# A change to a kernel

A Trainium2 kernel in raw Bass. Each change is traced through the code before it is run; then its result is given, and at the end why.

## The inputs

The reference program's inputs, by name, type and shape:

~~~text
L0_attn_x: float32 [16, 512, 128]
L0_attn_gate_w: float32 [8, 128]
L0_attn_q_w: float32 [128, 128]
L0_attn_k_w: float32 [8, 128, 128]
L0_attn_v_w: float32 [8, 128, 128]
L0_attn_fmq1_w: float32 [16, 16]
L0_attn_fmq2_w: float32 [16, 16]
L0_attn_fmk1_w: float32 [16, 16]
L0_attn_fmk2_w: float32 [16, 16]
L0_attn_norm_w: float32 [16]
L0_attn_o_w: float32 [128, 128]
L0_ffn_lin0_w: float32 [128, 128]
L0_ffn_lin0_b: float32 [128]
L0_ffn_swi1_w1: float32 [128, 128]
L0_ffn_swi1_b1: float32 [128]
L0_ffn_swi1_w2: float32 [128, 128]
L0_ffn_swi1_b2: float32 [128]
L0_ffn_gate_w: float32 [8, 128]
L0_ffn_exp_w1: float32 [8, 128, 128]
L0_ffn_exp_w3: float32 [8, 128, 128]
L0_ffn_exp_w2: float32 [8, 128, 128]
L0_ffn_sh_w1: float32 [128, 256]
L0_ffn_sh_w3: float32 [128, 256]
L0_ffn_sh_w2: float32 [256, 128]
L0_ffn_lin1_w: float32 [128, 128]
L0_ffn_lin1_b: float32 [128]
L0_ffn_swi2_w1: float32 [128, 128]
L0_ffn_swi2_b1: float32 [128]
L0_ffn_swi2_w2: float32 [128, 128]
L0_ffn_swi2_b2: float32 [128]
L0_c: float32 [16, 128]
L0_wmod: float32 [128, 768]
~~~

## The kernel

This version passes the check below. Parts that the changes do not touch are left out, as marked.

~~~python
from contextlib import ExitStack
import concourse.bass as bass
from concourse import mybir
ALU = mybir.AluOpType
ACT = mybir.ActivationFunctionType
AX = mybir.AxisListType
F32 = mybir.dt.float32
F32R = mybir.dt.float32r
BF16 = mybir.dt.bfloat16
U32 = mybir.dt.uint32
I32 = mybir.dt.int32
P = 128
D = 128
NB = 16
S = 512
NT = S // P
TILES = NB * NT
E = 8
TOPA = 2
TOPF = 4
CAP = 256
H = 8
DK = 16
ROW = 2 * D
KV = 3 * P
SUPER = (4, 4, 4, 4)
BLOCKS = tuple(-(-(NT * TOPA * n + E - 1) // 4) * 4 for n in SUPER)
NS = len(SUPER)
B0 = tuple(sum(SUPER[:s]) for s in range(NS + 1))
C0 = tuple(sum(BLOCKS[:s]) for s in range(NS + 1))
# ... lines 31 to 35 left out
LOW = -1.0e30
# ... lines 37 to 42 left out
def adaln_block(nc, x, gate_wT, q_w, k_w, v_wT, fmT, norm_c, o_wT, lin0, lin0_b, s1w1, s1b1, s1w2, s1b2, fgateT,
                ew1, ew3, ew2, shw1, shw3, shw2, lin1, lin1_b, s2w1, s2b1, s2w2, s2b2, cT, wmod, out):
    ctx = ExitStack()
    with ctx:
        def sb(name, shape, dt=F32):
            return ctx.enter_context(nc.sbuf_tensor(name, shape, dt))
        def sem(name):
            return ctx.enter_context(nc.semaphore(name))
# ... lines 51 to 53 left out
        bank = [ctx.enter_context(nc.psum_tensor(f"bank{i}", [P, 512], F32)) for i in range(4)]
        wide = ctx.enter_context(nc.psum_tensor("wide", [P, 4, 512], F32))
        bank += [wide[:, i, :] for i in range(4)]
        PASSES = ((0, 0), (1, 0), (0, 1))
# ... lines 58 to 64 stand in the diff
        column = sb("column", [P, P])
        eslot = sb("eslot", [P, E])
        mods = sb("mods", [P, 6, NB])
        gF = sb("gF", [P, E])
        mat = sb("mat", [P, 6, P])
        bias = sb("bias", [P, 6])
# ... lines 71 to 73 left out
        wslot = sb("wslot", [P, TILES, TOPA])
# ... lines 75 to 81 left out
        def pb(name, shape, dt=F32):
            return pa.enter_context(nc.sbuf_tensor(name, shape, dt))
        kvw = pb("kvw", [P, E * KV])
        kvv = kvw[:, :].rearrange("p (e c) -> p e c", c=KV)
        oT = pb("oT", [P, P])
        gA = pb("gA", [P, E])
        pp = ExitStack()
        def kept(name, shape, dt=F32):
            return pp.enter_context(nc.sbuf_tensor(name, shape, dt))
        gst = kept("gst", [P, 2, NT * TOPA, D])
        NV = NT * H + NT
        var = kept("var", [P, NV])
# ... lines 94 to 96 left out
        work = kept("work", [P, 4, S])
# ... lines 98 to 100 left out
        RT = 4 * NT
        choice = kept("choice", [P, 5, RT, E])
        left, one, equal, picked, ex = (choice[:, i, :, :] for i in range(5))
        top = kept("top", [P, RT])
# ... lines 105 to 108 left out
        tw = [gst[:, i // 2, 4 * (i % 2):4 * (i % 2) + 4, :].rearrange("p a (t e) -> p (a t) e", e=E) for i in range(4)]
# ... lines 110 to 113 left out
        counts = spare[:, 640:640 + 3 * P].rearrange("p (s e t) -> p s e t", s=3, e=E)
# ... lines 115 to 119 left out
        steps128 = tiny[:, 608:608 + NT * max(SUPER)]
        before = wq[:, :, :, :].rearrange("p b e i -> p (b e i)")[:, 0:E * E].rearrange("p (e f) -> p e f", e=E)
# ... lines 122 to 127 stand in the diff
            return ph.enter_context(nc.sbuf_tensor(name, shape, dt))
        zero = early("zero", [P, 1, ZW])
        fm = early("fm", [P, 4, P])
        kw_raw = early("kw_raw", [P, E, P])
        wmod_s = early("wmod_s", [P, 6 * P])
# ... lines 133 to 163 stand in the diff
        s_mask = sem("masks_made")
        s_zero = sem("zero_made")
        s_z = [sem(f"rows_zeroed{s}") for s in range(NS)]
        s_silu = sem("c_silu")
        s_mod = sem("mod_product")
        s_fold = sem("kq_folded")
# ... lines 170 to 178 left out
        s_qp = sem("q_products")
        s_q1 = sem("q1_copied")
        s_qf = sem("q_features")
        s_lgp = sem("logit_products")
        s_hb = sem("h_turned")
        s_hqh = sem("h_rows_kept")
        s_lg = sem("logits_kept")
        s_qb = sem("q_turned")
        s_hqq = sem("q_rows_kept")
        s_e0 = sem("exponent_in")
        s_e1 = sem("exponent_out")
# ... lines 190 to 201 stand in the diff
        s_lc = sem("linear_turned_copied")
        s_lp = sem("linear_products")
        w1s, w3s, w2s = (hq[:, t:t + (E + SH) // 2, :].rearrange("p t (a c) -> p (t a) c", c=P)
                         for t in range(TILES - 3 * (E + SH) // 2, TILES, (E + SH) // 2))
        s_routed = sem("tiles_routed")
# ... lines 207 to 217 left out
        def norm_stats(dve, link, mean, stats, var, t):
            link(dve.tensor_tensor(mean, stats[:, :, 1], stats[:, :, 4], ALU.add))
            link(dve.tensor_scalar(mean, mean, 0.5, None, ALU.mult))
            link(dve.tensor_tensor(t, stats[:, :, 1], stats[:, :, 4], ALU.subtract))
            link(dve.tensor_tensor(t, t, t, ALU.mult))
# ... lines 223 to 236 stand in the diff
            tiles = tiles_of(B0[s0], B0[s1])
            return [v[:, tiles, :] for v in (tw[0], tw[1], tw[3], tw[2], selp, lg)] + [v[:, tiles] for v in ta]
        count = [0]
        def chained(dve, ins):
# ... lines 241 to 246 stand in the diff
            many = s1 - s0
            chained(dve, dve.tensor_copy(pos.rearrange("p (s t) e -> p s (t e)", s=many), ps[:, :, 0:size * E]))
            chained(dve, dve.tensor_copy(upto.rearrange("p (s t) e -> p s (t e)", s=many),
                                         ps[:, :, size * E:2 * size * E]))
        def bases(dve, s0, s1, part):
            one, two, upto, t, prod, pos, m, kept, row = views(s0, s1)
            size = NT * SUPER[0]
            many, sub = s1 - s0, slice(s0, s1)
            us = upto.rearrange("p (s t) e -> p s t e", s=many)
            ps = pos.rearrange("p (s t) e -> p s t e", s=many)
            cn, sf, nk, ba = counts[:, 0:many], shift[:, 0:many], nblk[:, sub, :], base[:, sub, :]
            if part == 0:
                chained(dve, dve.tensor_tensor(cn, us[:, :, size - 1, :].unsqueeze(3).to_broadcast([P, many, E, size]),
                                               steps128[:, :].unsqueeze(1).unsqueeze(1)
                                               .to_broadcast([P, many, E, size]), ALU.is_gt))
                chained(dve, dve.tensor_reduce(nk, cn, AX.X, ALU.add))
            else:
                chained(dve, dve.tensor_tensor(sf, before[:, :, :].unsqueeze(1).to_broadcast([P, many, E, E]),
                                               nk.unsqueeze(2).to_broadcast([P, many, E, E]), ALU.mult))
                chained(dve, dve.tensor_reduce(ba, sf, AX.X, ALU.add))
                chained(dve, dve.tensor_scalar(ba, ba, float(P), None, ALU.mult))
                chained(dve, dve.tensor_tensor(ps, ps, ba.unsqueeze(2).to_broadcast([P, many, size, E]), ALU.add))
        def indices(dve, s0, s1, s):
            one, two, upto, t, prod, pos, m, kept, row = views(s0, s1)
            chained(dve, dve.tensor_tensor(prod, (one, two)[s], pos, ALU.mult))
            chained(dve, dve.tensor_reduce(row, prod, AX.X, ALU.add))
            chained(dve, dve.tensor_copy(idxs[:, tiles_of(B0[s0], B0[s1]), s], row))
        def segments(dve, s0, s1, part):
            one, two, upto, t, prod, pos, m, kept, row = views(s0, s1)
            many, nb, size, sub = s1 - s0, SUPER[0], NT * SUPER[0], slice(s0, s1)
            se, sg, lm = segend[:, sub], segbeg[:, sub], limit[:, sub]
            if part == 0:
                for s in range(s0, s1):
                    ub = upto[:, size * (s - s0):size * (s - s0 + 1), :].rearrange("p (b i) e -> p b i e", i=NT)
                    chained(dve, dve.tensor_tensor(segend[:, s], ub[:, :, NT - 1, :],
                                                   base[:, s, :].unsqueeze(1).to_broadcast([P, nb, E]), ALU.add))
            elif part == 1:
                chained(dve, dve.tensor_scalar(lm, se, -float(CAP), None, ALU.add))
                chained(dve, dve.tensor_tensor(prod.rearrange("p (b i) e -> p b i e", i=NT),
                                               pos.rearrange("p (b i) e -> p b i e", i=NT),
                                               lm.rearrange("p s b e -> p (s b) e").unsqueeze(2)
                                               .to_broadcast([P, many * nb, NT, E]), ALU.is_ge))
            else:
                chained(dve, dve.tensor_copy(sg[:, :, 0, :], base[:, sub, :]))
                chained(dve, dve.tensor_copy(sg[:, :, 1:nb, :], se[:, :, 0:nb - 1, :]))
        def table(dve, s, part):
# ... lines 293 to 324 left out
            else:
                ps = bank[3][:, 3 * P:3 * P + nk] if s else bank[2][:, 0:nk]
                dve.wait_ge(s_last, s + 1)
                chained(dve, dve.tensor_tensor(erel[:, C0[s] + 1:C0[s + 1]], ps[:, 0:nk - 1],
                                               first[:, C0[s] + 1:C0[s + 1]], ALU.subtract))
# ... lines 330 to 358 stand in the diff
            for n in range(4):
                sp.dma_start(x_all[:, n * q:(n + 1) * q, :], xv[:, n * q:(n + 1) * q, :]).then_inc(s_x[n], 16)
                if n == 0:
                    for dst, src in ((cT_s[:, :], cT), (wmod_s[:, :], wmod), (q_raw[:, :], q_w),
                                     (fm[:, :, :], fmT.rearrange("f k c -> k f c")), (gA[:, :], gate_wT),
                                     (normc[:, :], norm_c), (kw_raw[:, :, :], k_w.rearrange("e k c -> k e c"))):
                        sp.dma_start(dst, src).then_inc(s_w0, 16)
            def zero_rows(s):
                zr = BLOCKS[s] * ROW // ZW
# ... lines 368 to 375 stand in the diff
                sp.dma_start(bias[:, n:n + 1], src).then_inc(s_wts, 16)
            for dst, src in ((oT[:, :], o_wT), (gF[:, :], fgateT), (kvv[:, :, P:2 * P], v_wT.rearrange("e c k -> c e k")),
# ... lines 378 to 380 left out
                             (w1s[:, E:E + SH, :], shw1.rearrange("d (s h) -> d s h", s=SH)),
# ... lines 382 to 388 stand in the diff
        def routing_gpsimd(pool):
            made = [0]
            def link(ins):
                made[0] += 1
                ins.then_inc(s_mask, 1)
                pool.wait_ge(s_mask, made[0])
            pool.memset(zero[:, :, :], 0.0).then_inc(s_zero, 1)
# ... lines 396 to 402 stand in the diff
                                    pattern=[[-DK, H], [0, DK]], channel_multiplier=1))
            link(pool.affine_select(out=hv, in_=hv, compare_op=ALU.is_ge, fill=0.0, base=DK - 1,
# ... lines 405 to 427 left out
            link(pool.memset(ones[:, :], 1.0))
# ... lines 429 to 434 stand in the diff
                                   ALU.subtract).then_inc(s_wl, 1)
            pool.wait_ge(s_z[0], 16)
            pool.wait_ge(s_hqh, SUPER[0])
            pool.wait_ge(s_hqq, SUPER[0])
            pool.wait_ge(s_routed, 1)
# ... lines 440 to 450 stand in the diff
            act.wait_ge(s_w0, 16 * NW0)
            act.activation(cT_s[:, :], cT_s[:, :], ACT.Silu).then_inc(s_silu, 1)
            act.wait_ge(s_fold, 1)
            act.activation(q1T[:, :], bank[6][:, 0:P], ACT.Copy).then_inc(s_wcopy, 1)
            act.activation(q2T[:, :], bank[6][:, P:2 * P], ACT.Copy).then_inc(s_wcopy, 1)
            for e in range(E):
                act.wait_ge(s_fold, 2 + e)
                act.activation(kvv[:, e, 0:P], bank[e % 4][:, 0:P], ACT.Copy)
                act.activation(kvv[:, e, 2 * P:3 * P], bank[e % 4][:, P:2 * P], ACT.Copy).then_inc(s_wcopy, 1)
            def deviation(n, lo, hi):
# ... lines 461 to 471 stand in the diff
                    act.wait_ge(s_xT, i + 1)
                    act.activation(hT[:, u, :], bank[0][:, :], ACT.Identity, bias=mods[:, 0, bass.ds(i, 1)],
# ... lines 474 to 482 left out
                if at:
                    act.wait_ge(s_qb, i)
                    act.activation(hq[:, bass.ds((i - 1) * NT, NT), D:ROW],
                                   bank[7][:, :].rearrange("p (i d) -> p i d", d=D), ACT.Copy).then_inc(s_hqq, 1)
            def split_weights():
                act.wait_ge(s_wts, 16 * NW1)
# ... lines 489 to 512 stand in the diff
            for j in range(6):
                mm = pe.matmul(bank[7][:, j * NB:(j + 1) * NB], wmod_s[:, j * P:(j + 1) * P], cT_s[:, :],
                               start=True, stop=True)
            mm.then_inc(s_mod, 1)
            pe.wait_ge(s_bd, 1)
            mm = pe.matmul(bank[6][:, 0:2 * P], q_raw[:, :], fm[:, 0:2, :].rearrange("p f c -> p (f c)"),
# ... lines 519 to 528 left out
            def step(i, u, at):
# ... lines 530 to 548 left out
                if at < NB:
# ... lines 550 to 552 left out
                    pe.matmul(bank[3 + 2 * u][:, :], q2T[:, :], hT[:, u, :], start=True,
# ... lines 554 to 560 stand in the diff
                    for k in range(NT):
# ... lines 562 to 597 stand in the diff
            def stats_of(b):
                if b % QUARTER == 0:
                    dve.wait_ge(s_x[b // QUARTER], 16)
                for t in range(NT * b, NT * b + NT):
                    dve.bn_stats(stats[:, t, :], x_all[:, t, :]).then_inc(s_ch, 1)
                count[0] += NT
            def norm_of(n, lo, hi):
                tiles = tiles_of(lo, hi)
                dve.wait_ge(s_ch, count[0])
                norm_stats(dve, link, mean[:, tiles], stats[:, tiles, :], ta[0][:, tiles], ta[2][:, tiles])
                dve.sem_inc(s_var, 1)
                dve.wait_ge(s_sq, n)
                newton(dve, link, ta[1][:, tiles], ta[0][:, tiles], rstd[:, tiles], ta[2][:, tiles])
            def bound_gates():
                for j in (2, 5):
                    link(dve.tensor_scalar(sgn[:, :], mods[:, j, :], 0.0, 2.0, ALU.is_ge, ALU.mult))
                    link(dve.tensor_scalar(sgn[:, :], sgn[:, :], -1.0, None, ALU.add))
                    link(dve.tensor_tensor(mods[:, j, :], mods[:, j, :], sgn[:, :], ALU.mult))
                    link(dve.tensor_scalar(mods[:, j, :], mods[:, j, :], 0.25, None, ALU.max))
                    link(dve.tensor_tensor(mods[:, j, :], mods[:, j, :], sgn[:, :], ALU.mult))
            for b in range(QUARTER):
                stats_of(b)
            dve.wait_ge(s_mask, MASKS)
            dve.wait_ge(s_w0, 16 * NW0)
# ... lines 622 to 635 stand in the diff
                    t = b * NT + k
                    ins = dve.tensor_scalar(xh[:, u, k, :], x_all[:, t, :], mean[:, bass.ds(t, 1)],
                                            rstd[:, bass.ds(t, 1)], ALU.subtract, ALU.mult)
                ins.then_inc(s_xh, 1)
            def step(i, u, at):
                if at < NB - 1:
                    normalise(i + 1, 1 - u)
                if at:
                    dve.wait_ge(s_lgp, i)
                    dve.tensor_copy(lg[:, bass.ds((i - 1) * NT, NT), :],
                                    bank[1][:, 0:NT * E].rearrange("p (i e) -> p i e", e=E)).then_inc(s_lg, 1)
                if at < NB:
                    dve.wait_ge(s_q1, i + 1)
# ... lines 649 to 690 stand in the diff
                elif i == COUNT + 1:
                    bases(dve, 0, 1, 0)
                    bases(dve, 0, 1, 1)
# ... lines 694 to 724 stand in the diff
        s_g = [sem("rows_gathered0"), sem("rows_gathered1")]
# ... lines 726 to 758 left out
        def at(step, slot, batches=NB):
# ... lines 760 to 766 left out
        def post_pool(pool, slot):
            for k in range(NT * TOPA):
                b = at(max(k // 2, k - 2) - GATHER, slot)
                if b is not None:
                    u, s = b % 2, sum(b >= x for x in B0[1:])
                    if k == 0:
                        for i in range(2):
# ... lines 774 to 779 stand in the diff
                                            bounds_check=BLOCKS[s] * P - 1, oob_is_err=False).then_inc(s_g[u], 16)
# ... lines 781 to 788 left out
        def post_copies(act, slot):
# ... lines 790 to 798 left out
            if b is not None:
                act.wait_ge(s_fT, b + 1)
                act.activation(jh[:, :], bank[3][:, :], ACT.Identity, bias=mods[:, 3, b:b + 1],
                               scale=mods[:, 4, b:b + 1]).then_inc(s_fh, 1)
# ... lines 803 to 808 stand in the diff
# ... lines 809 to 811 left out
                act.activation(wrow[:, :, :], bank[3][0:E * NT, :].rearrange("q (b t) -> q b t", t=P),
                               ACT.Copy).then_inc(s_wc, 1)
        def post_act(act, slot):
            for half in range(2):
# ... lines 816 to 822 stand in the diff
                    ins.then_inc(s_gw, 1)
# ... lines 824 to 840 left out
        def post_pe(pe, slot):
# ... lines 842 to 872 left out
# ... lines 873 to 878 stand in the diff
# ... lines 879 to 922 left out
                def link(n, ins):
                    ins.then_inc(s_nc, 1)
                    dve.wait_ge(s_nc, CHAIN * b + n)
# ... lines 926 to 941 left out
                def link(n, ins):
                    ins.then_inc(s_rk, 1)
                    dve.wait_ge(s_rk, ROUTE * r + n)
# ... lines 945 to 1024 left out
        def load_weights(sp, b):
            if b % 4 == 0:
                sp.wait_ge(s_cw, 16 * (b // 4 + 1))
            sp.dma_start(rows_of(1 - b % 2, 0, E),
                         cw[b].unsqueeze(0).to_broadcast([P, E * NT, P])).then_inc(s_cb[b % 2], 16)
        ph = ExitStack()
# ... lines 1031 to 1040 stand in the diff
        assert NT * B0[1] >= 16
        oTs = tb("oTs", [P, 2 * P])
        ob = tb("ob", [P, 2, 2, D])
        s_ld = [sem(f"rows_loaded{i}") for i in range(3)]
        s_t = sem("rows_turned")
# ... lines 1046 to 1052 stand in the diff
        s_kx = sem("k_heads_split")
# ... lines 1054 to 1066 left out
            return 0 <= n < NBK
# ... lines 1068 to 1080 stand in the diff
            for n in ITERATIONS:
# ... lines 1082 to 1113 left out
        def attention_scalar(act):
# ... lines 1115 to 1151 left out
            def output_rows(g):
                act.wait_ge(s_ot, g + 1)
                act.wait_ge(s_kt, min(g + 3, PAIRS))
                if g >= 2:
# ... lines 1156 to 1164 stand in the diff
                    keep_outputs(h)
# ... lines 1166 to 1171 left out
                if odd and here(h + 2):
# ... lines 1173 to 1178 stand in the diff
            place = [pe.alloc_register(f"expert{i}") for i in range(4)]
            def turn(g):
# ... lines 1181 to 1215 left out
            def scores(n):
# ... lines 1217 to 1220 left out
                for par in range(2):
                    for p in range(4):
                        r = slice(32 * p, 32 * p + 32)
                        mm = pe.matmul(wide[:, p, par * P:(par + 1) * P], kx[r, n // 2 % 2, par, a * P:(a + 1) * P],
                                       turned[r, n // 2 % 3, 1, a, :], start=True, stop=True)
                mm.then_inc(s_s, 1)
            def last_ends(n):
                for s in range(1, NS):
                    if n == TABLE[s] + 8:
# ... lines 1230 to 1236 stand in the diff
                for step, semaphore in ((0, s_onc), (1, s_yc), (2, s_x2), (9, s_fh), (13, s_sg),
# ... lines 1238 to 1268 left out
            for n in ITERATIONS:
# ... lines 1270 to 1283 left out
                    turn_k(h + 2)
# ... lines 1285 to 1290 stand in the diff
        def attention_vector(dve):
# ... lines 1292 to 1320 left out
            def mask_q(n):
# ... lines 1322 to 1324 left out
                dve.scalar_tensor_tensor(out=qm[:, n % 4, :], in0=column[:, :], scalar=erel[:, n:n + 1],
# ... lines 1326 to 1335 stand in the diff
                if is_block(n + 1):
# ... lines 1337 to 1365 left out
        RING = 3
# ... lines 1367 to 1584 left out
~~~

## The check

Each version is built for the chip and then run in the instruction-level simulator with its race detector on. The run must end, and the outputs must be finite and agree with the reference within bounds. A version can fail by a data race, a semaphore race, a deadlock, NaN or inf, wrong values, a read of memory that it has not written, or a refusal by the build. The simulator fills memory that was never written with NaN and refuses most reads of bytes that still belong to an earlier tile. The race detector takes semaphore waits and drains, with what follows from them, as order. Queue order serves between TensorE's matmuls and transposes, except in the row-tile case below; on another engine it does not order a compute instruction's write after an earlier compute instruction's read, whatever the distance. It also counts as data races, when nothing orders them, two engines on one PSUM bank and 32-partition quadrant, reads included; two matmuls from different row tiles of one tiling mode into one bank and quadrant; and two Pool instructions in which different Q7 cores both read or both write the same 16 partitions, the cores being counted from each operand's start partition. A wait on an engine's compute instruction covers its earlier compute instructions. Most reads of SBUF or PSUM bytes last written under another tensor's name are refused, padding included.

## Change 1, to the kernel above

~~~diff
--- before.py
+++ after.py
@@ -58,7 +58,6 @@
         x_all = sb("x_all", [P, TILES, D])
         hq = sb("hq", [P, TILES, ROW])
         ident = sb("ident", [P, P])
-        identb = sb("identb", [P, P], BF16)
         headm = sb("headm", [P, P])
         parity = sb("parity", [P, 2])
         reach = sb("reach", [P, 2, P])
@@ -122,6 +121,9 @@
         sel127 = logit[:, :, :].rearrange("p t e -> p (t e)")
         slot, first, ends = (wfull[:, :, :].rearrange("q b t -> q (b t)")[:, NBK * i:NBK * i + NBK] for i in range(3))
         which = kept("which", [P, NBK])
+        normc = kept("normc", [P, 1])
+        tri = kept("tri", [P, P], BF16)
+        ones = kept("ones", [P, P], BF16)
         ta = [kept(f"ta{i}", [P, TILES]) for i in range(3)]
         ph = ExitStack()
         def early(name, shape, dt=F32):
@@ -133,31 +135,32 @@
         q_raw = early("q_raw", [P, P])
         q1T = early("q1T", [P, P])
         q2T = early("q2T", [P, P])
-        tri = early("tri", [P, P], BF16)
-        ones = early("ones", [P, P], BF16)
         stats = early("stats", [P, TILES, 6])
         mean = early("mean", [P, TILES])
         rstd = early("rstd", [P, TILES])
         cT_s = early("cT_s", [P, NB])
-        normc = early("normc", [P, 1])
         sgn = early("sgn", [P, NB])
         xh = early("xh", [P, 2, NT, D])
         hT = early("hT", [P, 2, S])
         q1s = early("q1s", [P, 2, S])
         qT = early("qT", [P, 2, S])
-        selb = early("selb", [P, TILES, E], BF16)
-        linT = xh[:, 0, 0:2, :]
-        MASKS = 18 + 2 * NS
+        selb = early("selb", [P, NT * B0[2], E], BF16)
+        selb_late = hq[:, 0, D:ROW].bitcast(BF16).rearrange("p (t e) -> p t e", e=E)
+        linT = work[:, 3, 0:2 * P].rearrange("p (a c) -> p a c", c=P)
+        def chosen(s0, s1):
+            if s0 < 2:
+                return selb[:, NT * B0[s0]:NT * B0[s1], :]
+            return selb_late[:, NT * (B0[s0] - B0[2]):NT * (B0[s1] - B0[2]), :]
+        MASKS = 17 + 2 * NS
         NW0, NW1 = 7, 1 + 6 + 6 + 8
         QUARTER = NB // 4
         assert all(s == SUPER[0] for s in SUPER)
-        NORM = {QUARTER - 1: (2 * QUARTER, 3 * QUARTER), 2 * QUARTER - 1: (3 * QUARTER, NB)}
-        CHOOSE1 = {4: 0, 9: 1, 13: 2, 16: 3}
-        CHOOSE2 = {5: 0, 10: 1, 14: 2}
-        EXPONENT = {6: 0, 11: 1, 15: 2}
-        COUNT = 7
-        TABLE = {1: 4, 2: 18, 3: 32}
-        WEIGHTS = 46
+        NORM = {2: (QUARTER, 2 * QUARTER), 6: (2 * QUARTER, 3 * QUARTER), 10: (3 * QUARTER, NB)}
+        COUNT = 6
+        CHOOSE, COUNTS, BASES, SEGMENTS = 1, (8, 10), 12, 16
+        TABLE = {1: 20, 2: 30, 3: 40}
+        EXPONENT, WEIGHTS = 50, 52
+        LINEAR = 60
         s_x = [sem(f"x_loaded{i}") for i in range(4)]
         s_w0 = sem("routing_weights_loaded")
         s_wts = sem("other_weights_loaded")
@@ -190,12 +193,12 @@
         s_selb = sem("selection_ready")
         s_cnt = sem("counts_ready")
         s_cc0 = sem("counts_copied")
+        s_kc = sem("later_counts_copied")
         s_seg = sem("segment_ends_ready")
         s_last = sem("last_ends_spread")
         s_tab = sem("block_tables_ready")
         s_ws = sem("slot_weights_ready")
         s_lin = sem("linear_kept")
-        s_free = sem("stage_one_left")
         s_wh = sem("weights_high_parts")
         s_wl = sem("weights_low_parts")
         s_lt = sem("linear_turned")
@@ -223,14 +226,6 @@
             link(dve.tensor_scalar(t, t, 0.25, EPS, ALU.mult, ALU.add))
             link(dve.tensor_tensor(var, stats[:, :, 2], stats[:, :, 5], ALU.add))
             link(dve.scalar_tensor_tensor(out=var, in0=var, scalar=1.0 / D, in1=t, op0=ALU.mult, op1=ALU.add))
-        def pick(dve, link, left, first, t, m):
-            n = left.shape[1]
-            link(dve.tensor_reduce(m, left, AX.X, ALU.max))
-            mb = m.unsqueeze(2).to_broadcast([P, n, E])
-            link(dve.tensor_tensor(t, left, mb, ALU.is_equal))
-            link(dve.tensor_tensor(t, t, eslot[:, :].unsqueeze(1).to_broadcast([P, n, E]), ALU.mult))
-            link(dve.tensor_reduce(m, t, AX.X, ALU.max))
-            link(dve.tensor_tensor(first, t, mb, ALU.is_equal))
         def tiles_of(lo, hi):
             return slice(NT * lo, NT * hi)
         def views(s0, s1):
@@ -241,6 +236,32 @@
             count[0] += 1
             ins.then_inc(s_ch, 1)
             dve.wait_ge(s_ch, count[0])
+        def choose(dve, s0, s1, part):
+            one, two, left, t, prod, pos, m, kept, row = views(s0, s1)
+            tiles = tiles_of(B0[s0], B0[s1])
+            n = NT * (B0[s1] - B0[s0])
+            src, best = (pos, one) if part < 3 else (left, two)
+            top = wslot[:, tiles, part // 3 % 2]
+            if part == 0:
+                dve.wait_ge(s_lg, B0[s1])
+            if part in (0, 3):
+                chained(dve, dve.tensor_reduce(top, src, AX.X, ALU.max))
+                chained(dve, dve.tensor_tensor(t, src, top.unsqueeze(2).to_broadcast([P, n, E]), ALU.is_equal))
+            elif part in (1, 4):
+                chained(dve, dve.tensor_tensor(t, t, eslot[:, :].unsqueeze(1).to_broadcast([P, n, E]), ALU.mult))
+                chained(dve, dve.tensor_reduce(m, t, AX.X, ALU.max))
+            elif part in (2, 5):
+                chained(dve, dve.tensor_tensor(best, t, m.unsqueeze(2).to_broadcast([P, n, E]), ALU.is_equal))
+                if part == 2:
+                    chained(dve, dve.scalar_tensor_tensor(out=left, in0=one, scalar=LOW, in1=pos, op0=ALU.mult,
+                                                          op1=ALU.add))
+                else:
+                    chained(dve, dve.tensor_tensor(chosen(s0, s1), one, two, ALU.add))
+                    dve.sem_inc(s_selb, 1)
+            else:
+                chained(dve, dve.tensor_tensor(wslot[:, tiles, 1], wslot[:, tiles, 1], wslot[:, tiles, 0],
+                                               ALU.subtract))
+                dve.sem_inc(s_e0, 1)
         def keep_counts(dve, s0, s1, ps):
             one, two, upto, t, prod, pos, m, kept, row = views(s0, s1)
             size = NT * SUPER[0]
@@ -330,29 +351,70 @@
                 chained(dve, dve.memset(erel[:, C0[s]:C0[s] + 1], -1.0))
                 chained(dve, dve.tensor_scalar(carry[:, cs], erel[:, cs], float(P), None, ALU.is_gt))
                 dve.sem_inc(s_tab, 1)
-        def slot_weights(dve, s0, s1, part):
-            one, two, upto, t, prod, pos, m, kept, row = views(s0, s1)
+        def slot_weights(dve, part):
+            one, two, upto, t, prod, pos, m, kept, row = views(0, NS)
             if part == 0:
-                chained(dve, dve.tensor_tensor(t, t, prod, ALU.mult))
+                dve.wait_ge(s_e1, 1)
+                chained(dve, dve.tensor_scalar(kept, wslot[:, :, 1], 1.0, None, ALU.add))
+                chained(dve, dve.reciprocal(kept, kept))
+            elif part == 3:
+                chained(dve, dve.tensor_tensor(wslot[:, :, 0], m, kept, ALU.mult))
+                chained(dve, dve.tensor_tensor(kept, kept, wslot[:, :, 1], ALU.mult))
+            elif part in (1, 4):
+                chained(dve, dve.tensor_tensor(t, (one, two)[part // 4], prod, ALU.mult))
+            elif part in (2, 5):
+                chained(dve, dve.tensor_reduce(m, t, AX.X, ALU.add))
             else:
-                chained(dve, dve.tensor_tensor(prod, (one, two)[part - 1], t, ALU.mult))
-                chained(dve, dve.tensor_reduce(wslot[:, tiles_of(B0[s0], B0[s1]), part - 1], prod, AX.X, ALU.add))
-                if part == 2:
-                    dve.sem_inc(s_ws, 1)
+                chained(dve, dve.tensor_tensor(wslot[:, :, 1], m, kept, ALU.mult))
+                dve.sem_inc(s_ws, 1)
         def late_tables(dve, n):
-            if n in (-6, -5):
-                bases(dve, 1, NS, n + 6)
+            if n == -6:
+                table(dve, 0, 9)
+                dve.wait_ge(s_cnt, 2)
+                keep_counts(dve, 1, 2, wide[:, 1:2, :])
+            elif n == -5:
+                bases(dve, 1, 2, 0)
+                bases(dve, 1, 2, 1)
             elif n in (-4, -3):
-                indices(dve, 1, NS, n + 4)
+                indices(dve, 1, 2, n + 4)
                 if n == -3:
                     dve.sem_inc(s_routed, 1)
             elif 0 <= n < 3:
-                segments(dve, 1, NS, n)
-            elif WEIGHTS <= n < WEIGHTS + 3:
-                slot_weights(dve, 1, NS, n - WEIGHTS)
+                segments(dve, 1, 2, n)
+            for s in (2, 3):
+                if n == COUNTS[s - 2] + 1:
+                    dve.wait_ge(s_cnt, s + 1)
+                    keep_counts(dve, s, s + 1, bank[3][:, 2 * P:4 * P].unsqueeze(1))
+                    dve.sem_inc(s_kc, 1)
+            if CHOOSE <= n < CHOOSE + 7:
+                choose(dve, 2, NS, n - CHOOSE)
+            elif BASES <= n < BASES + 2:
+                bases(dve, 2, NS, n - BASES)
+            elif BASES + 2 <= n < BASES + 4:
+                indices(dve, 2, NS, n - BASES - 2)
+                if n == BASES + 3:
+                    dve.sem_inc(s_routed, 1)
+            elif SEGMENTS <= n < SEGMENTS + 3:
+                segments(dve, 2, NS, n - SEGMENTS)
+            elif WEIGHTS <= n < WEIGHTS + 7:
+                slot_weights(dve, n - WEIGHTS)
             for s in range(1, NS):
                 if TABLE[s] <= n < TABLE[s] + 10:
                     table(dve, s, n - TABLE[s])
+            if n == LINEAR:
+                dve.wait_ge(s_wts, 16 * NW1)
+                chained(dve, dve.tensor_scalar(oT[:, :], oT[:, :], normc[:, 0:1], None, ALU.mult))
+        def count_group(pe, s, ps):
+            pe.wait_ge(s_selb, min(s, 2) + 1)
+            nt = NT * SUPER[s]
+            flat = chosen(s, s + 1).rearrange("p t e -> p (t e)")
+            for d in range(nt):
+                pe.matmul(ps[:, d * E:nt * E], (ones if d else tri)[:, :], flat[:, 0:(nt - d) * E],
+                          start=(d == 0), stop=(d == nt - 1), skip_group_check=True)
+            for d in range(nt):
+                mm = pe.matmul(ps[:, (nt + d) * E:2 * nt * E], ones[:, :], flat[:, 0:(nt - d) * E],
+                               start=(d == 0), stop=(d == nt - 1), skip_group_check=True)
+            mm.then_inc(s_cnt, 1)
         def routing_sync(sp):
             xv = x.rearrange("b (i p) d -> p (b i) d", p=P)
             q = TILES // 4
@@ -368,8 +430,6 @@
                 sp.dma_start(hs[s].rearrange("(p r) w -> p (r w)", p=P)
                              .rearrange("p (r w) -> p r w", w=ZW),
                              zero[:, :, :].to_broadcast([P, zr, ZW])).then_inc(s_z[s], 16)
-            sp.wait_ge(s_zero, 1)
-            zero_rows(0)
             for n, src in enumerate((lin0, s1w1, s1w2, lin1, s2w1, s2w2)):
                 sp.dma_start(mat[:, n, :], src).then_inc(s_wts, 16)
             for n, src in enumerate((lin0_b, s1b1, s1b2, lin1_b, s2b1, s2b2)):
@@ -382,7 +442,8 @@
                              (w3s[:, E:E + SH, :], shw3.rearrange("d (s h) -> d s h", s=SH)),
                              (w2s[:, E:E + SH, :], shw2.rearrange("(s h) d -> h s d", s=SH))):
                 sp.dma_start(dst, src).then_inc(s_wts, 16)
-            for s in range(1, NS):
+            sp.wait_ge(s_zero, 1)
+            for s in range(NS):
                 zero_rows(s)
             for s in range(NS):
                 sp.wait_ge(s_z[s], 16)
@@ -396,7 +457,6 @@
             link(pool.memset(ident[:, :], 0.0))
             link(pool.affine_select(out=ident[:, :], in_=ident[:, :], compare_op=ALU.not_equal, fill=1.0, base=0,
                                     pattern=[[-1, P]], channel_multiplier=1))
-            link(pool.tensor_copy(identb[:, :], ident[:, :]))
             link(pool.memset(headm[:, :], 1.0))
             hv = headm[:, :].rearrange("p (h d) -> p h d", d=DK)
             link(pool.affine_select(out=hv, in_=hv, compare_op=ALU.is_ge, fill=0.0, base=0,
@@ -429,6 +489,9 @@
             link(pool.iota(eslot[:, :], [[-1, E]], base=E, channel_multiplier=0,
                            allow_small_or_imprecise_dtypes=True))
             assert made[0] == MASKS
+            pool.wait_ge(s_mod, 1)
+            pool.wait_ge(s_fold, 1 + E)
+            pool.memset(vx[:, :, :, :], 0.0).then_inc(s_vx, 1)
             for n, (w, parts) in enumerate(((w1s, w1p), (w3s, w3p), (w2s, w2p))):
                 pool.wait_ge(s_wh, n + 1)
                 pool.tensor_tensor(parts[:, 1, :, :], w[:, :, :], parts[:, 0, :, :],
@@ -440,11 +503,11 @@
             for t in range(NT * SUPER[0]):
                 turn, third = divmod(t, 3)
                 if third == 0:
-                    pool.wait_ge(s_qb, 9 + turn)
+                    pool.wait_ge(s_qb, 8 + turn)
                 elif third == 1:
-                    pool.wait_ge(s_hb, 10 + turn)
+                    pool.wait_ge(s_hb, 9 + turn)
                 else:
-                    pool.wait_ge(s_qp, min(11 + turn, NB))
+                    pool.wait_ge(s_qp, 10 + turn)
                 for k in range(TOPA):
                     scatter(pool, t, k)
         def routing_scalar(act):
@@ -461,11 +524,7 @@
                 act.wait_ge(s_var, n)
                 tiles = tiles_of(lo, hi)
                 act.activation(ta[1][:, tiles], ta[0][:, tiles], ACT.Sqrt).then_inc(s_sq, 1)
-            def exponent(s):
-                tiles = tiles_of(B0[s], B0[s + 1])
-                act.wait_ge(s_e0, s + 1)
-                act.activation(tw[2][:, tiles, :], tw[2][:, tiles, :], ACT.Exp).then_inc(s_e1, 1)
-            deviation(1, 0, 2 * QUARTER)
+            deviation(1, 0, QUARTER)
             act.wait_ge(s_mods, 1)
             def step(i, u, at):
                 if at < NB:
@@ -489,24 +548,13 @@
                 for w, parts in ((w1s, w1p), (w3s, w3p), (w2s, w2p)):
                     act.activation(parts[:, 0, :, :], w[:, :, :], ACT.Copy).then_inc(s_wh, 1)
             for i in range(NB + 1):
-                if i == NB // 2:
+                if i == 3:
                     split_weights()
                 if i == NB - 4:
                     act.wait_ge(s_wl, 3)
                 step(i, i % 2, i)
                 if i in NORM:
                     deviation(2 + list(NORM).index(i), *NORM[i])
-                if i in EXPONENT:
-                    exponent(EXPONENT[i])
-            exponent(NS - 1)
-            act.wait_ge(s_lt, 1)
-            act.activation(linT[:, :, :], bank[3][:, 0:2 * P].rearrange("p (a c) -> p a c", c=P),
-                           ACT.Copy).then_inc(s_lc, 1)
-            act.wait_ge(s_lp, 1)
-            for n, m in enumerate((1, 2, 4, 5)):
-                act.activation(mat[:, m, :], bank[3][:, n * P:(n + 1) * P], ACT.Copy)
-                ins = act.activation(bias[:, m:m + 1], wide[:, 0, n:n + 1], ACT.Identity, bias=bias[:, m:m + 1])
-            ins.then_inc(s_lin, 1)
         def routing_tensor(pe):
             pe.wait_ge(s_w0, 16 * NW0)
             pe.wait_ge(s_silu, 1)
@@ -554,7 +602,7 @@
                               stop=True).then_inc(s_qp, 1)
                 if i == COUNT:
                     pe.wait_ge(s_lg, i)
-                    count(0, bank[1])
+                    count_group(pe, 0, bank[1])
                 if at:
                     pe.wait_ge(s_qf, i)
                     past(pe, s_hqq, i - 1)
@@ -562,36 +610,15 @@
                         mm = pe.transpose(bank[7][:, k * P:(k + 1) * P], qT[:, 1 - u, k * P:(k + 1) * P],
                                           ident[:, :])
                     mm.then_inc(s_qb, 1)
-            def count(s, ps):
-                pe.wait_ge(s_selb, s + 1)
-                nt = NT * SUPER[s]
-                flat = selb[:, NT * B0[s]:NT * B0[s + 1], :].rearrange("p t e -> p (t e)")
-                for d in range(nt):
-                    pe.matmul(ps[:, d * E:nt * E], (ones if d else tri)[:, :], flat[:, 0:(nt - d) * E],
-                              start=(d == 0), stop=(d == nt - 1), skip_group_check=True)
-                for d in range(nt):
-                    mm = pe.matmul(ps[:, (nt + d) * E:2 * nt * E], ones[:, :], flat[:, 0:(nt - d) * E],
-                                   start=(d == 0), stop=(d == nt - 1), skip_group_check=True)
-                mm.then_inc(s_cnt, 1)
             for i in range(NB + 1):
                 step(i, i % 2, i)
+            pe.wait_ge(s_qf, NB)
+            pe.wait_ge(s_seg, 1)
+            pe.matmul(bank[2][:, 0:C0[1]], sel127[:, :], ends[:, 0:C0[1]], start=True, stop=True).then_inc(s_last, 1)
+            count_group(pe, 1, wide[:, 1, :])
             pe.wait_ge(s_hqh, NB)
             pe.wait_ge(s_hqq, NB)
-            pe.wait_ge(s_wts, 16 * NW1)
-            pe.wait_ge(s_qf, NB)
-            pe.transpose(bank[3][:, 0:P], mat[:, 0, :], ident[:, :])
-            pe.transpose(bank[3][:, P:2 * P], mat[:, 3, :], ident[:, :]).then_inc(s_lt, 1)
-            for s in (1, 2):
-                count(s, wide[:, s, :])
-            pe.wait_ge(s_lc, 1)
-            for n, m in enumerate((1, 2, 4, 5)):
-                pe.matmul(bank[3][:, n * P:(n + 1) * P], linT[:, n // 2, :], mat[:, m, :], start=True, stop=True)
-                mm = pe.matmul(wide[:, 0, n:n + 1], mat[:, m, :], bias[:, m // 3 * 3:m // 3 * 3 + 1],
-                               start=True, stop=True)
-            mm.then_inc(s_lp, 1)
-            pe.wait_ge(s_seg, 1)
-            pe.matmul(bank[2][:, 0:C0[1]], sel127[:, :], ends[:, 0:C0[1]], start=True, stop=True).then_inc(s_last, 1)
-            count(3, wide[:, 3, :])
+            pe.wait_ge(s_lg, NB)
         def routing_vector(dve):
             def link(ins):
                 chained(dve, ins)
@@ -622,14 +649,12 @@
             for f in range(4):
                 ins = dve.tensor_tensor(fm[:, f, :], fm[:, f, :], headm[:, :], ALU.mult)
             ins.then_inc(s_bd, 1)
-            for b in range(QUARTER, 2 * QUARTER):
-                stats_of(b)
             dve.wait_ge(s_mod, 1)
             link(dve.tensor_copy(mods[:, :, :], bank[7][:, 0:6 * NB].rearrange("p (j b) -> p j b", b=NB)))
             for j in (1, 4):
                 link(dve.tensor_scalar(mods[:, j, :], mods[:, j, :], 1.0, None, ALU.add))
             dve.sem_inc(s_mods, 1)
-            norm_of(1, 0, 2 * QUARTER)
+            norm_of(1, 0, QUARTER)
             def normalise(b, u):
                 past(dve, s_xT, b - 1)
                 for k in range(NT):
@@ -649,42 +674,29 @@
                     past(dve, s_qb, i - 1)
                     dve.scalar_tensor_tensor(out=qT[:, u, :], in0=bank[3 + 2 * u][:, :], scalar=DK ** -0.5,
                                              in1=q1s[:, u, :], op0=ALU.mult, op1=ALU.mult).then_inc(s_qf, 1)
-            def choose_first(s):
-                one, two, left, t, prod, pos, m, kept, row = views(s, s + 1)
-                dve.wait_ge(s_lg, B0[s + 1])
-                pick(dve, link, pos, one, t, m)
-                link(dve.scalar_tensor_tensor(out=left, in0=one, scalar=LOW, in1=pos, op0=ALU.mult, op1=ALU.add))
-            def choose_second(s):
-                one, two, left, t, prod, pos, m, kept, row = views(s, s + 1)
-                pick(dve, link, left, two, t, m)
-                link(dve.tensor_tensor(left, one, two, ALU.add))
-                link(dve.tensor_copy(selb[:, tiles_of(B0[s], B0[s + 1]), :], left))
-                dve.sem_inc(s_selb, 1)
-                link(dve.tensor_reduce(m, pos, AX.X, ALU.max))
-                link(dve.tensor_tensor(t, pos, m.unsqueeze(2).to_broadcast([P, NT * SUPER[s], E]), ALU.subtract))
-                dve.sem_inc(s_e0, 1)
-            def choice_weights(s):
-                one, two, left, t, prod, pos, m, kept, row = views(s, s + 1)
-                dve.wait_ge(s_e1, s + 1)
-                link(dve.tensor_tensor(t, t, left, ALU.mult))
-                link(dve.tensor_reduce(m, t, AX.X, ALU.add))
-                link(dve.reciprocal(kept, m))
-                link(dve.tensor_tensor(t, t, kept.unsqueeze(2).to_broadcast([P, NT * SUPER[s], E]), ALU.mult))
             normalise(0, 0)
             for i in range(NB + 1):
                 step(i, i % 2, i)
-                if i < 2 * QUARTER:
-                    stats_of(2 * QUARTER + i)
-                if i == 1:
-                    bound_gates()
+                if i < 2:
+                    stats_of(QUARTER + 2 * i)
+                    stats_of(QUARTER + 2 * i + 1)
+                elif 3 <= i < 2 * QUARTER + 3:
+                    stats_of(2 * QUARTER + i - 3)
                 if i in NORM:
                     norm_of(2 + list(NORM).index(i), *NORM[i])
-                if i in CHOOSE1:
-                    choose_first(CHOOSE1[i])
-                if i in CHOOSE2:
-                    choose_second(CHOOSE2[i])
-                if i == COUNT:
-                    choice_weights(0)
+                if i == 3:
+                    bound_gates()
+                    for par in range(2):
+                        link(dve.tensor_reduce(parity[:, par:par + 1],
+                                               headm[:, :].rearrange("p (h r) -> p h r", r=2 * DK)[:, :, par * DK],
+                                               AX.X, ALU.add))
+                elif i == 4:
+                    for part in range(3):
+                        choose(dve, 0, 1, part)
+                elif i == 5:
+                    for part in range(3, 7):
+                        choose(dve, 0, 1, part)
+                elif i == COUNT:
                     dve.wait_ge(s_cnt, 1)
                     keep_counts(dve, 0, 1, bank[1][:, :].unsqueeze(1))
                     dve.sem_inc(s_cc0, 1)
@@ -694,31 +706,24 @@
                     indices(dve, 0, 1, 0)
                     indices(dve, 0, 1, 1)
                     dve.sem_inc(s_routed, 1)
-                elif i == COUNT + 4:
+                elif i == COUNT + 2:
                     for part in range(3):
                         segments(dve, 0, 1, part)
+                elif i == COUNT + 3:
                     for part in range(3):
                         table(dve, 0, part)
                 elif i == COUNT + 5:
+                    for part in range(3, 6):
+                        table(dve, 0, part)
+                elif i == COUNT + 6:
+                    for part in range(6, 9):
+                        table(dve, 0, part)
+                elif i == COUNT + 7:
+                    for part in range(3):
+                        choose(dve, 1, 2, part)
+                elif i == COUNT + 8:
                     for part in range(3, 7):
-                        table(dve, 0, part)
-                    choice_weights(1)
-                elif i == COUNT + 8:
-                    table(dve, 0, 7)
-                    table(dve, 0, 8)
-                    for part in range(3):
-                        slot_weights(dve, 0, 1, part)
-            choose_second(NS - 1)
-            table(dve, 0, 9)
-            choice_weights(2)
-            choice_weights(3)
-            for par in range(2):
-                link(dve.tensor_reduce(parity[:, par:par + 1],
-                                       headm[:, :].rearrange("p (h r) -> p h r", r=2 * DK)[:, :, par * DK],
-                                       AX.X, ALU.add))
-            link(dve.tensor_scalar(oT[:, :], oT[:, :], normc[:, 0:1], None, ALU.mult))
-            dve.wait_ge(s_cnt, NS)
-            keep_counts(dve, 1, NS, wide[:, 1:NS, :])
+                        choose(dve, 1, 2, part)
         ph.close()
         h_all = hq[:, :, D:ROW]
         s_os = [sem("attended_stored0"), sem("attended_stored1")]
@@ -774,6 +779,8 @@
                             pool.wait_ge(s_os[i], 16 * ((C0[s + 1] // 2 + 1 - i) // 2))
                         if b >= 2:
                             pool.wait_ge(s_onT, b - 1)
+                        else:
+                            pool.wait_ge(s_ws, 1)
                     t = b * NT + k // TOPA
                     pool.indirect_dma_start(gst[:, u, k, :], None, orow[s],
                                             bass.IndirectOffsetOnAxis(idxs[:, t, k % TOPA:k % TOPA + 1], 0),
@@ -803,6 +810,8 @@
             b = at(13, slot)
             if b is not None:
                 act.wait_ge(s_w1, b + 1)
+                if b == 0:
+                    act.wait_ge(s_lin, 2)
                 act.activation(js[:, :], bank[3][:, :], ACT.Silu, bias=bias[:, 1:2]).then_inc(s_sg, 1)
             r = group(SPREAD, slot)
             if r is not None:
@@ -816,7 +825,7 @@
                 b = at(half - 10, slot)
                 if b is not None:
                     act.wait_ge(s_g[b % 2], 16 * NT * TOPA * (b // 2 + 1))
-                    act.wait_ge(s_ws, 2)
+                    act.wait_ge(s_ws, 1)
                     for k in range(4 * half, 4 * half + 4):
                         ins = act.activation(gst[:, b % 2, k, :], gst[:, b % 2, k, :], ACT.Copy,
                                              scale=wslot[:, b * NT + k // TOPA, k % TOPA:k % TOPA + 1])
@@ -873,6 +882,8 @@
             b = at(13, slot)
             if b is not None:
                 pe.wait_ge(s_fh, b + 1)
+                if b == 0:
+                    pe.wait_ge(s_lin, 2)
                 if b + 1 < NB:
                     pe.wait_ge(s_x2, b + 2)
                 product(mat[:, 1, :], jh[:, :]).then_inc(s_w1, 1)
@@ -1031,10 +1042,10 @@
         def tb(name, shape, dt=F32):
             return ph.enter_context(nc.sbuf_tensor(name, shape, dt))
         rows = tb("rows", [P, 3, 2, ROW])
+        k1s = tb("k1s", [P, 2, P])
+        vx = tb("vx", [P, 6, H, 2 * DK])
         turned = tb("turned", [P, 3, 2, 2, P])
-        k1s = tb("k1s", [P, 2, P])
         kx = tb("kx", [P, 2, 2, 2 * P])
-        vx = tb("vx", [P, 6, H, 2 * DK])
         att = tb("att", [P, 2, 4, 2 * P])
         sh = tb("sh", [P, 2, P])
         kf, km, qm, sm = (hq[:, 4 * i:4 * i + 4, 0:D] for i in range(4))
@@ -1046,7 +1057,8 @@
         s_te = sem("turned_copied")
         s_kv = sem("k_v_products")
         s_ve = sem("k1_v_copied")
-        s_vz = sem("zeros_between")
+        s_vz = sem("first_state_zero")
+        s_vx = sem("zeros_between")
         s_kf = sem("k_features")
         s_km = sem("k_features_masked")
         s_kt = sem("k_turned")
@@ -1068,13 +1080,13 @@
         ITERATIONS = range(-6, NBK)
         def attention_gpsimd(pool):
             sent = [NT * TOPA * B0[1]]
-            pool.wait_ge(s_routed, 2)
             def scatters(n):
                 for s in range(1, NS):
                     lo, hi = NT * TOPA * B0[s], NT * TOPA * B0[s + 1]
                     begin, end = max(C0[s - 1] - 6, 0), C0[s] - 14
                     while lo <= sent[0] < hi and (sent[0] - lo) * (end - begin) <= (n - begin) * (hi - lo):
                         if sent[0] == lo:
+                            pool.wait_ge(s_routed, min(s, 2) + 1)
                             pool.wait_ge(s_z[s], 16)
                         scatter(pool, sent[0] // TOPA, sent[0] % TOPA)
                         sent[0] += 1
@@ -1156,9 +1168,24 @@
                     act.wait_ge(s_os[g % 2], 16 * (g // 2))
                 act.activation(ob[:, g % 2, :, :].rearrange("p a d -> p (a d)"), bank[0][:, 2 * P:4 * P],
                                ACT.Copy).then_inc(s_oe, 1)
-            act.wait_ge(s_lin, 1)
-            act.activation(var[:, 0:1], bias[:, 1:2], ACT.Silu)
-            act.wait_ge(s_vz, 1)
+            def linear(n):
+                if n == LINEAR:
+                    act.wait_ge(s_lt, 1)
+                    act.activation(linT[:, :, :], bank[3][:, 0:2 * P].rearrange("p (a c) -> p a c", c=P),
+                                   ACT.Copy).then_inc(s_lc, 1)
+                for step, pair in ((2, (1, 2)), (4, (4, 5))):
+                    if n == LINEAR + step:
+                        act.wait_ge(s_lp, step // 2)
+                        for i, m in enumerate(pair):
+                            act.activation(mat[:, m, :], bank[3][:, i * P:(i + 1) * P], ACT.Copy)
+                            ins = act.activation(bias[:, m:m + 1], bank[3][:, 2 * P + i:2 * P + i + 1], ACT.Identity,
+                                                 bias=bias[:, m:m + 1])
+                        ins.then_inc(s_lin, 1)
+            def exponent(n):
+                if n == EXPONENT:
+                    act.wait_ge(s_e0, 3)
+                    act.activation(wslot[:, :, 1], wslot[:, :, 1], ACT.Exp).then_inc(s_e1, 1)
+            act.wait_ge(s_vx, 1)
             for n in ITERATIONS:
                 h, odd = divmod(n, 2)
                 if odd and here(h):
@@ -1173,6 +1200,8 @@
                     split_heads(h + 2)
                 if odd and here(h):
                     output_rows(h)
+                exponent(n)
+                linear(n)
                 post_copies(act, n)
                 post_act(act, n)
         def attention_tensor(pe):
@@ -1230,7 +1259,34 @@
                         pe.wait_ge(s_seg, s + 1)
                         pe.matmul(bank[3][:, 3 * P:3 * P + BLOCKS[s]], sel127[:, :], ends[:, C0[s]:C0[s + 1]],
                                   start=True, stop=True).then_inc(s_last, 1)
+            def counts(n):
+                for s in (2, 3):
+                    if n == COUNTS[s - 2]:
+                        count_group(pe, s, bank[3][:, 2 * P:4 * P])
+            def linear(n):
+                if n == LINEAR:
+                    pe.wait_ge(s_wts, 16 * NW1)
+                    pe.wait_ge(s_ws, 1)
+                    pe.transpose(bank[3][:, 0:P], mat[:, 0, :], ident[:, :])
+                    pe.transpose(bank[3][:, P:2 * P], mat[:, 3, :], ident[:, :]).then_inc(s_lt, 1)
+                for step, pair in ((2, (1, 2)), (4, (4, 5))):
+                    if n == LINEAR + step:
+                        pe.wait_ge(s_lc, 1)
+                        for i, m in enumerate(pair):
+                            pe.matmul(bank[3][:, i * P:(i + 1) * P], linT[:, m // 3, :], mat[:, m, :], start=True,
+                                      stop=True)
+                            mm = pe.matmul(bank[3][:, 2 * P + i:2 * P + i + 1], mat[:, m, :],
+                                           bias[:, m // 3 * 3:m // 3 * 3 + 1], start=True, stop=True)
+                        mm.then_inc(s_lp, 1)
             def states(g, n):
+                for s in (2, 3):
+                    if n == COUNTS[s - 2] + 2:
+                        pe.wait_ge(s_kc, s - 1)
+                if n == LINEAR + 2:
+                    pe.wait_ge(s_lc, 1)
+                for step in (2, 4):
+                    if n == LINEAR + step + 2:
+                        pe.wait_ge(s_lin, step // 2)
                 for s in range(1, NS):
                     if n == TABLE[s] + 10:
                         pe.wait_ge(s_tab, s + 1)
@@ -1285,6 +1341,8 @@
                 if not odd and here(h + 1):
                     pe.wait_ge(s_sh, h + 2)
                 last_ends(n)
+                counts(n)
+                linear(n)
                 post_pe(pe, n)
                 if is_block(n + 1):
                     carried(n + 1)
@@ -1326,10 +1384,7 @@
                                          in1=turned[:, n // 2 % 3, 1, n % 2, :], op0=ALU.is_lt,
                                          op1=ALU.mult).then_inc(s_qm, 1)
             dve.wait_ge(s_scat[0], 16 * NT * TOPA * SUPER[0])
-            dve.wait_ge(s_cnt, NS)
-            dve.wait_ge(s_lin, 1)
-            dve.memset(sm[:, 3, :], 0.0)
-            dve.memset(vx[:, :, :, :], 0.0).then_inc(s_vz, 1)
+            dve.memset(sm[:, 3, :], 0.0).then_inc(s_vz, 1)
             dve.wait_ge(s_vz, 1)
             for n in ITERATIONS:
                 h, odd = divmod(n, 2)
~~~

### Trace

1. Hunks in order.
   - Allocation: `identb` goes. `normc`, `tri`, `ones` move from `early` to `kept`. `selb` shrinks to 32 tiles. `selb_late` becomes a bf16 view of `hq[:, 0, D:ROW]`, and `linT` a view of `work[:, 3]`.
   - Constants: `MASKS` 18→17, new `NORM`, `COUNT` 6, and new slots for choice, counts, tables, exponent and linear.
   - Semaphores: `s_kc` and `s_vx` added, `s_free` dropped.
   - `pick` becomes `choose`; `slot_weights` is rewritten; `late_tables` grows; `count_group` is shared.
   - Sync: all zero rows go after the weights. Pool: one mask link fewer, a `vx` memset, new scatter pacing. Scalar: `split_weights` at i=3; exponent and linear move into attention.
   - PE: count groups 2 and 3 and the linear products move to bank 3 in attention. DVE: the routing schedule is rebuilt.
   - Post: waits on `s_ws` and `s_lin`. The second phase reorders `k1s`, `vx`, `turned`.

2. Masks. `link(pool.tensor_copy(identb...))` is the only link removed, so 18 + 2·NS becomes 17 + 2·NS. The assert holds on that difference.

3. Statistics. The prologue covers batches 0..3, then `norm_of(1, 0, 4)`. Trip i=0 adds batches 4, 5 and i=1 adds 6, 7; i=2 normalises 4..7. `normalise(4)` runs in step 3. Trips 3..10 add 8..15. The norm at 6 needs 8..11, and trip 6 has just added 11. The norm at 10 needs 15, added in trip 10. `normalise(8)` is in step 7 and `normalise(12)` in step 11. ACT's `deviation` numbers 2, 3, 4 match. Closed.

4. Could trip 6 deadlock, with a norm and the count together? PE at i=6 waits `s_lg` 6, posted at the front of DVE step 6, and `s_selb` 1, posted at i=5. PE then makes `s_qb` 6, ACT finishes step 6 and takes the square root, and DVE leaves `norm_of` and meets `s_cnt` 1. The printed waits form no cycle.

5. Choice arithmetic. In parts 0..2 `part // 3 % 2` is 0, so column 0 holds the maximum. In parts 3..5 it is 1, the second maximum, taken from `left` = one·LOW + pos. Part 6 leaves second − first. ACT takes the exponential after `s_e0` 3; the calls (0,1), (1,2) and (2,4) make exactly three. Then `kept` = 1/(1+e). Parts 1..3 give slot 0 mask·kept and kept·e; parts 4..6 give slot 1. `(one, two)[part // 4]` is one for part 1 and two for part 4. This is the two-way softmax with the capacity mask. Right.

6. Semaphore totals.
   - `s_selb`: 3 increments; waits 1, 2, 3, 3.
   - `s_cnt`: 4 increments in PE order; waits 1, 2, 3, 4.
   - `s_routed`: from trip COUNT+1, n=−3 and n=15; scatters wait 1, 2, 3, 3, and those for s=2 start at n=34.
   - `s_kc`: 2 increments; waits 1 and 2.
   - `s_lp` and `s_lin`: 2 each. `s_lc`: 1.

   All are met.

7. Is `selb_late` clobbered or racing? It needs 32·8 bf16 = 512 B, and `hq[:, 0, D:ROW]` is 128 fp32 = 512 B. Scatter DMAs read tile 0 earlier; `dve.wait_ge(s_scat[0], ...)` precedes the loop and the write is at n=6. PE reads at n=8 and n=10 after `s_selb` 3. It is one tensor, so no name changes. Closed.

8. Do positions overwrite live logits? `pos` is `lg` and `left` is `upto`. `choose(2, NS)` ends at n=7. `keep_counts` writes tiles 32..47 at n=9 and 48..63 at n=11. For s=1, choice is in trips 13 and 14 and the copy at n=−6. `prod` is last written by `segments` at n=17 and read by `slot_weights` from n=53. Closed.

9. The memset of `vx` while stage one still runs. In the second phase `rows` is 6144 B and `k1s` 1024 B, so `vx` covers 7168..13312. In the first, `zero` is 4·ZW, `fm` 2048, `kw_raw` 4096, `wmod_s` 3072. The line giving ZW is left out. With ZW = 1024 (40·256/1024 = 10 repeats) `kw_raw` is 6144..10240 and `wmod_s` 10240..13312, so `vx` ends exactly where `wmod_s` ends. `pool.wait_ge(s_mod, 1)` covers the printed reads of `wmod_s`, and `s_fold` ≥ 9 the folds. The exact fit explains the reorder. ACT waits `s_vx` before writing v parts.

10. Other overlays. `turned` 13312..19456, `kx` to 23552 and `att` to 31744 lie over statistics, `xh`, `hT`, `q1s`, `qT`. ACT leaves its stage after `s_qb` 16, which needs `s_qf` 16 and so DVE's step 15, past norms and choices. `selb`, at 33408..33920, lies under `oTs` and `ob`, whose writes follow later PE products; PE reads `selb` before attention. Closed under the same ZW.

11. Bank 3 counts. At n=8 PE writes columns 2P..4P after `pe.wait_ge(s_sh, h + 2)`. DVE copies at n=9, and `states` at n=10 waits `s_kc` 1 before reuse. This is the write, read, wait pattern of TABLE+8, +9, +10. The new count slots, 8 and 10, are even, as those are. The Trainium skill's PSUM page forbids two engines on one bank and quadrant, and the handoffs keep that.

12. Linear products. PE waits `s_ws` at n=60, turns into bank 3, and ACT copies to `linT`. n=62 waits `s_lc`, n=64 waits `s_lin` 1, n=66 waits `s_lin` 2. `m // 3` picks 0 for 1, 2 and 1 for 4, 5. Bias columns 2P+i sit outside the products. Each matmul is start and stop, so clearing the bank's bits, as the PSUM page describes for `first_mm`, loses no open sum. Whether a post step uses bank 3 or `work[:, 3]` in 60..66 depends on `at`, left out.

13. Gather into `gst`, which holds `tw`. For b<2 Pool now waits `s_ws` 1, set at n=58 after the last read. ACT's scaling waits the same. If `at` puts that ACT step before slot 58, ACT stalls the loop; `at` is left out. The added first-batch `s_lin` 2 waits imply step 13 beyond slot 64.

14. `oT` is scaled at DVE n=60, after `s_wts`. Its first PE read is in a post step behind Pool's normalised rows, which wait for DVE's `s_nc`; its slot also follows `at`.

15. ACT no longer waits `s_vz`. `table(dve, 0, 9)` reads bank 2 and `keep_counts` reads `wide[:, 1]`, both now at n=−6. Scores into `wide`, from n=−1, use k heads split from DVE's k features, made after n=−6. For bank 2, could an attention product land before DVE's read? The turn and product bodies are left out. Products pick experts by registers loaded from the block tables, which suggests order through `s_tab`, but the line is unseen. PE's new `pe.wait_ge(s_lg, NB)` covers bank 1 but not this bank 2 read, which comes later. Open, as a possible race.

16. Space. `kept` grows by about 516 B and `identb` returns 256 B. The total cannot be formed.

17. Weighing. No printed line gives a certain fault; counts, slices and arithmetic all close. The riskiest new access is Pool's early memset of `vx`, closed by `pool.wait_ge(s_mod, 1)` and `pool.wait_ge(s_fold, 1 + E)` if ZW is 1024. What stays open is bank 2 at n=−6 and the slots given by `at`; a failure would most likely be a data race, next a deadlock. The forecast is a pass.

Verdict before the run: it passes the check (chance of passing: 68 in 100).

### Result

The version passed the check. It also gave the right result on a Trainium2 chip.

## Why change 1 passed

A near version read memory that it had not written, or went out of bounds:

~~~text
RuntimeError: Attempt to read data for sbuf tensor normc (id: 61) accessed memory that's potentially conflicting with
  - turned (line 1043, 
~~~

From that version to this one:

~~~diff
--- before.py
+++ after.py
@@ -122,4 +122,5 @@
         slot, first, ends = (wfull[:, :, :].rearrange("q b t -> q (b t)")[:, NBK * i:NBK * i + NBK] for i in range(3))
         which = kept("which", [P, NBK])
+        normc = kept("normc", [P, 1])
         tri = kept("tri", [P, P], BF16)
         ones = kept("ones", [P, P], BF16)
@@ -139,5 +140,4 @@
         rstd = early("rstd", [P, TILES])
         cT_s = early("cT_s", [P, NB])
-        normc = early("normc", [P, 1])
         sgn = early("sgn", [P, NB])
         xh = early("xh", [P, 2, NT, D])
@@ -1043,7 +1043,7 @@
             return ph.enter_context(nc.sbuf_tensor(name, shape, dt))
         rows = tb("rows", [P, 3, 2, ROW])
+        k1s = tb("k1s", [P, 2, P])
         vx = tb("vx", [P, 6, H, 2 * DK])
         turned = tb("turned", [P, 3, 2, 2, P])
-        k1s = tb("k1s", [P, 2, P])
         kx = tb("kx", [P, 2, 2, 2 * P])
         att = tb("att", [P, 2, 4, 2 * P])
~~~

The riskiest change moves a read across a lifetime. `oT` used to be scaled by `normc[:, 0:1]` in `routing_vector`, before `ph.close()`. Now `late_tables` does it at `n == LINEAR`, n=60, after `ph.close()` has released the `early` tensors and the second phase has taken their bytes. The line that keeps it right is `normc = kept("normc", [P, 1])`: that tensor is not in `ph`, so no `tb` tensor covers it.

The near version had `normc = early("normc", [P, 1])`. Its run stopped on a read of `normc` that conflicts with `turned`. With unpadded sizes and ZW taken as 1024 (its line is left out), the early `normc` would sit at 16960, and `turned` in that version would span 12288..18432. The late scaling is the only printed read of `normc` after the release, so it is likely the read named.

The deciding rule comes from the check and the message: most reads of bytes last written under another tensor's name are refused, and the read of `normc` was one. In the kernel before the change, `early` was enough because the scaling came before the release. `tri` and `ones` needed the same move, since `count_group` reads them at n=8 and n=10.

The trace in hindsight. The forecast was right, but the decisive hazard was never closed. Step 1 listed that `normc` moves to `kept`; step 14 placed the scaling at n=60 after `s_wts` and did not ask whether `normc` was still alive. Step 17 named the `vx` memset as riskiest instead.

The printed counts recompute. "The exact fit explains the reorder" in step 9 is a guess, and its offsets rest on the left-out ZW.

Steps 12 to 15 leaned on left-out lines: `at`, and the turn and product bodies. The pass settles bank 2 at n=-6, and the slots of the gather, scaling and linear steps, for the checker; the reported chip result was also right.

To carry over. When an operation is moved past the close of an allocation scope, check the lifetime of every operand it reads, small per-partition scalars and constant matrices included, as well as the semaphores around it.
